# A change to a kernel

A Trainium2 kernel in Tile. Each change is traced through the code before it is run; then its result is given, and at the end why.

## The inputs

From the reference program:

~~~python
kernel_name = 'mk_conv_preact_d2_conv_nchw256_ce9baf'
def setup_inputs(seed: int = 0):
    np.random.seed(seed)
    _w = jnp.asarray
    def _rec_inputs():
        import jax
        import jax.numpy as jnp
        _gk = jax.random.key(seed)
        x = -0.0003929 + 0.9999 * jax.random.normal(jax.random.fold_in(_gk, 1), (16, 256, 64, 64), jnp.float32)
        return x
    x = _rec_inputs()
    def _L0_conv_setup():
        import jax, jax.numpy as jnp
        import numpy as np
        DIM = 256
        HEADS = 4
        HEAD_DIM = 32
        HIDDEN = HEADS * HEAD_DIM
        EPS = 1e-12
        def rmsnorm(x, g):
            n = jnp.sqrt(jnp.sum(x * x, axis=1, keepdims=True))
            return x / jnp.maximum(n, EPS) * g * jnp.sqrt(jnp.float32(x.shape[1]))
        key = jax.random.key(seed)
        k1, k2, k3 = jax.random.split(key, 3)
        b, h, w = (16, 64, 64)
        x = jax.random.normal(k1, (b, DIM, h, w), dtype=jnp.float32)
        w_qkv = jax.random.normal(k2, (3 * HIDDEN, DIM), dtype=jnp.float32) / np.sqrt(DIM)
        w_out = jax.random.normal(k3, (DIM, HIDDEN), dtype=jnp.float32) / np.sqrt(HIDDEN)
        return {'x': x, 'g_norm': jnp.ones((1, DIM, 1, 1), jnp.float32), 'w_qkv': w_qkv, 'w_out': w_out, 'b_out': jnp.zeros((DIM,), jnp.float32), 'g_out': jnp.ones((1, DIM, 1, 1), jnp.float32)}
    _L0_conv_all = _L0_conv_setup()
    _L0_conv_in = {k: v for k, v in _L0_conv_all.items() if k in ('g_norm', 'w_qkv', 'w_out', 'b_out', 'g_out', )}
    del _L0_conv_all
    def _L1_conv_setup():
        import jax, jax.numpy as jnp
        import numpy as np
        from jax import lax
        B, C, H, W = (32, 256, 64, 64)
        E, K = (4, 2)
        TEMP = 2.0
        def _expert(x, dw_k, dw_b, pw_k, pw_b):
            h = lax.conv_general_dilated(x, dw_k, window_strides=(1, 1), padding='SAME', feature_group_count=x.shape[1], dimension_numbers=('NCHW', 'OIHW', 'NCHW'))
            h = h + dw_b[None, :, None, None]
            h = jax.nn.gelu(h, approximate=False)
            h = jnp.einsum('bchw,oc->bohw', h, pw_k) + pw_b[None, :, None, None]
            return h
        key = jax.random.key(seed)
        ks = jax.random.split(key, 7)
        x = jax.random.normal(ks[0], (B, C, H, W), dtype=jnp.float32)
        router_w = jax.random.normal(ks[1], (E, C), dtype=jnp.float32) / np.sqrt(C)
        router_b = jnp.zeros((E,), dtype=jnp.float32)
        dw_w = jax.random.normal(ks[2], (E, C, 1, 3, 3), dtype=jnp.float32) / 3.0
        dw_b = jax.random.normal(ks[3], (E, C), dtype=jnp.float32) * 0.01
        pw_w = jax.random.normal(ks[4], (E, C, C), dtype=jnp.float32) / np.sqrt(C)
        pw_b = jax.random.normal(ks[5], (E, C), dtype=jnp.float32) * 0.01
        return {'x': x, 'router_w': router_w, 'router_b': router_b, 'dw_w': dw_w, 'dw_b': dw_b, 'pw_w': pw_w, 'pw_b': pw_b}
    _L1_conv_all = _L1_conv_setup()
    _L1_conv_in = {k: v for k, v in _L1_conv_all.items() if k in ('router_w', 'router_b', 'dw_w', 'dw_b', 'pw_w', 'pw_b', )}
    del _L1_conv_all
    return {
        "x": x,
        "L0_conv_g_norm": _L0_conv_in["g_norm"],
        "L0_conv_w_qkv": _L0_conv_in["w_qkv"],
        "L0_conv_w_out": _L0_conv_in["w_out"],
        "L0_conv_b_out": _L0_conv_in["b_out"],
        "L0_conv_g_out": _L0_conv_in["g_out"],
        "L1_conv_router_w": _L1_conv_in["router_w"],
        "L1_conv_router_b": _L1_conv_in["router_b"],
        "L1_conv_dw_w": _L1_conv_in["dw_w"],
        "L1_conv_dw_b": _L1_conv_in["dw_b"],
        "L1_conv_pw_w": _L1_conv_in["pw_w"],
        "L1_conv_pw_b": _L1_conv_in["pw_b"],
    }
~~~

## The kernel

This version passes the check below. Parts that the changes do not touch are left out, as marked.

~~~python
import math
from contextlib import ExitStack
from functools import partial
import concourse.bass as bass
import concourse.tile as tile
from concourse import mybir
from concourse._compat import with_exitstack
from concourse.masks import make_identity
FP = mybir.dt.float32
AF = mybir.ActivationFunctionType
ALU = mybir.AluOpType
AX = mybir.AxisListType
PSUM = bass.MemoryType.PSUM
P = 128
NB = 16
C = 256
KH = 2
H = W = 64
NT = H * W
NH, HD = 4, 32
HID = NH * HD
NE = 4
# ... lines 23 to 27 left out
NG = 8
GT = NT // NG
NC = NT // P
CG = GT // P
GRP = 8
QKVW = 3 * HID + 1
GN_EPS = 1e-5
TAKEN = -3e38
SIDE_PACE = 1.8
RMS_EPS2 = 1e-24
NPC = 8
CH = P // NPC
CGR = P // CH
PW = W + 2
QA = QR // 2
PC = PW // 2
FC = 4 * (QA + 1) * PC
# ... lines 45 to 56 stand in the diff
    "experts": 8, "pick_rows": 1, "pick_row_bias": 1, "weigh": 1, "pick_bias": 0.5,
    "taps": 1, "taps_g": 0.5, "pick0": 0.5, "pw1": 11, "pick1": 0.5, "psp": 11,
# ... lines 59 to 64 stand in the diff
    nc = tc.nc
    const = ctx.enter_context(tc.tile_pool(name="const", bufs=1))
    work = ctx.enter_context(tc.tile_pool(name="work", bufs=2))
    small = ctx.enter_context(tc.tile_pool(name="small", bufs=3))
    banks = ctx.enter_context(tc.tile_pool(name="banks", bufs=7, space=PSUM))
    pcx = ctx.enter_context(tc.tile_pool(name="pcx", bufs=1, space=PSUM))
    hbm = ctx.enter_context(tc.tile_pool(name="hbm", bufs=2, space=bass.MemoryType.DRAM))
    ring = [const.tile([P, KH, 2, GT], FP, name=f"ring_{i}") for i in range(NRING)]
    def x1(b, g):
        n = b * NG + g
        return ring[n // 2 % NRING][:, :, n % 2]
    def x1c(b, j):
        return ring[(b * NQ + j) % NRING].rearrange("p k h t -> p k (h t)")
    def cols(ap, b, g):
        return ap[b].rearrange("(k p) t -> p k t", p=P)[:, :, g * GT : (g + 1) * GT]
    def load_x1(b, g):
        for k in range(KH):
            nc.sync.dma_start(out=x1(b, g)[:, k], in_=cols(x, b, g)[:, k])
    for g in range(NG):
        load_x1(0, g)
    ident = const.tile([P, P], FP, name="ident")
    make_identity(nc, ident)
    ones = const.tile([P, P], FP, name="ones")
    nc.gpsimd.memset(ones, 1.0)
# ... lines 89 to 105 left out
    hmask = block_mask("hmask", HD, HD ** -0.5)
# ... lines 107 to 114 left out
    nc.vector.tensor_reduce(piece, ident.rearrange("p (v c) -> p v c", c=CH), AX.X, ALU.add)
    chan = const.tile([P, CH], FP, name="chan")
    nc.vector.tensor_reduce(chan, ident.rearrange("p (v c) -> p c v", c=CH), AX.X, ALU.add)
# ... lines 118 to 122 left out
    nc.scalar.dma_start(out=bout, in_=b_out.to_broadcast([P, C]))
# ... lines 124 to 130 left out
    nc.scalar.dma_start(out=rb, in_=router_b.to_broadcast([P, NE]))
# ... lines 132 to 139 left out
    dwc = const.tile([P, CGR, NE, 9], FP, name="dwc")
    btab = const.tile([P, CGR, NE], FP, name="btab")
# ... lines 142 to 147 left out
    tab = const.tile([P, CGR, 2, 2, 2, NE], FP, name="tab")
    nc.gpsimd.memset(tab, 0.0)
    for o in range(2):
        for d in range(2):
            for p in range(2):
                for v in range(NPC):
                    ky, kx = v // 2 - o, 2 * d + 1 - v % 2 - p
                    if 0 <= ky <= 2 and 0 <= kx <= 2:
                        dst = tab[:, :, d, o, p]
                        nc.vector.scalar_tensor_tensor(
                            dst, dwc[:, :, :, 3 * ky + kx], piece[:, v : v + 1], dst,
                            ALU.mult, ALU.add,
                        )
    pd0 = const.tile([P, 2, 2, QA + 1, PC], FP, name="pd0")
    nc.gpsimd.memset(pd0, 0.0)
# ... lines 163 to 171 stand in the diff
        nc.gpsimd.tensor_tensor(out_t, out_t, mhalf[:, :n], ALU.pow)
    live = {}
    def new(pool, shape, tag, *key, bufs=None):
        kw = {} if bufs is None else {"bufs": bufs}
        t = pool.tile(shape, FP, tag=tag, name="_".join([tag, *map(str, key)]), **kw)
        live[(tag, *key)] = t
        return t
    def bank(*key):
        return banks.tile([P, 512], FP, tag="bank", name="_".join(map(str, key)))
    def load_a(b, g):
        nc.sync.dma_start(out=new(work, [P, KH, GT], "xa", b, g), in_=cols(x, b, g))
    def load_b(b, g):
        nc.sync.dma_start(out=new(work, [P, KH, GT], "xb", b, g), in_=cols(x, b, g))
    def stats(b, g):
        st = live["st", b] if g else new(small, [P, KH, NG, 6], "st", b, bufs=2)
        xa = live.pop(("xa", b, g)) if b else x1(b, g)
        for k in range(KH):
            nc.vector.bn_stats(st[:, k, g], xa[:, k])
    def gn0_mean(b):
        st, mv = live.pop(("st", b)), new(small, [P, KH, 2], "mv", b, bufs=2)
        for k in range(KH):
            nc.vector.bn_aggr(mv[:, k], st[:, k].rearrange("p g s -> p (g s)"))
        live["pg", b] = pg = bank("pg", b)[:, : 2 * KH]
        nc.tensor.matmul(pg, gmean, mv.rearrange("p k s -> p (k s)"), start=True, stop=True)
    def gn0_dev(b):
        gv, mv = new(small, [P, KH, 2], "gv", b, bufs=2), live.pop(("mv", b))
        nc.vector.tensor_copy(gv.rearrange("p k s -> p (k s)"), live.pop(("pg", b)))
# ... lines 199 to 201 left out
        live["pd", b] = pd = bank("pd", b)[:, :KH]
        nc.tensor.matmul(pd, gmean, dev, start=True, stop=True)
    def gn0_scale(b):
        var = new(small, [P, KH], "var", b, bufs=2)
        nc.vector.tensor_tensor(var, live["gv", b][:, :, 1], live.pop(("pd", b)), ALU.add)
        nm = new(small, [P, KH], "nm", b, bufs=4)
        nc.vector.tensor_scalar(nm, live.pop(("gv", b))[:, :, 0], -1.0, None, ALU.mult)
        rsqrt(new(small, [P, KH], "sc", b, bufs=2), var, ALU.add, GN_EPS, ALU.mult, 1.0)
    def gn0_bias(b):
        bi = new(small, [P, KH], "bi", b, bufs=2)
        nc.vector.tensor_tensor(bi, live["nm", b], live["sc", b], ALU.mult)
# ... lines 213 to 257 stand in the diff
        return live["e", b, g][:, :, :HID].rearrange("p c (h d) -> p c h d", d=HD)
    def q_sum(b, g):
        qs = new(small, [P, CG, NH], "qs", b, g, bufs=2)
        nc.vector.tensor_reduce(qs, qheads(b, g), AX.X, ALU.add)
        nc.vector.reciprocal(qs, qs)
    def q_norm(b, g):
        q4, qs = qheads(b, g), live.pop(("qs", b, g))
        nc.gpsimd.tensor_tensor(
            q4, q4, qs.unsqueeze(3).to_broadcast([P, CG, NH, HD]), ALU.mult
        )
    def q_turn(b, g):
        pt = live["ptq", b, g] = bank("ptq", b, g)
        e = live.pop(("e", b, g))
        for c in range(CG):
            nc.tensor.transpose(pt[:, c * P : (c + 1) * P], e[:, c, :HID], ident)
    def q_keep(b, g):
        nc.scalar.copy(new(work, [P, GT], "qt", b, g, bufs=9), live.pop(("ptq", b, g)))
# ... lines 275 to 288 stand in the diff
        nc.vector.tensor_tensor(new(work, [P, C], "mw", b), live.pop(("pm", b)), bout, ALU.add)
    def attend(b, g, hf):
        po = live["po", b, g, hf] = bank("po", b, g, hf).rearrange("p (c o) -> p c o", o=C)
        qt = live["qt", b, g]
        for c in range(2):
            n = 2 * hf + c
            nc.tensor.matmul(
                po[:, c], qt[:, n * P : (n + 1) * P], live["mw", b], start=True, stop=True
            )
    def out_squares(b, g, hf):
        ss = new(small, [P, 2], "ss", b, g, hf)
        for c in range(2):
            junk = work.tile([P, GT], FP, tag="junk", name=f"junk_{b}_{g}_{hf}_{c}", bufs=1)
            nc.scalar.activation(
                junk[:, :C], live["po", b, g, hf][:, c], AF.Square, accum_out=ss[:, c : c + 1]
            )
    def out_scale(b, g, hf):
        s = new(small, [P, 2], "s", b, g, hf)
        rsqrt(s, live.pop(("ss", b, g, hf)), ALU.max, RMS_EPS2, ALU.mult, 1.0 / C)
    def out_norm(b, g, hf):
        ob = new(work, [P, 2, C], "ob", b, g, hf, bufs=3)
        s = live.pop(("s", b, g, hf))
        nc.vector.tensor_tensor(
            ob, live.pop(("po", b, g, hf)), s.unsqueeze(2).to_broadcast([P, 2, C]), ALU.mult
        )
    def out_turn(b, g, k):
        tr = live["tr", b, g, k] = bank("tr", b, g, k)
        for c in range(CG):
            nc.tensor.transpose(
                tr[:, c * P : (c + 1) * P],
                live["ob", b, g, c // 2][:, c % 2, k * P : (k + 1) * P], ident,
            )
    def out_add(b, g, k):
        if g == 0 and k == 0:
            new(small, [P, 2, KH, NG], "sm", b, bufs=2)
        xin = x1(b, g)[:, k]
        nc.vector.scalar_tensor_tensor(
            xin, live.pop(("tr", b, g, k)), gout[:, k : k + 1], xin, ALU.mult, ALU.add,
            accum_out=live["sm", b][:, 0, k, g : g + 1],
        )
    def square_sums(b, g, k):
        junk = work.tile([P, GT], FP, tag="junk", name=f"sqj_{b}_{g}_{k}", bufs=1)
        nc.scalar.activation(
            junk, x1(b, g)[:, k], AF.Square, bias=live["nm", b][:, k : k + 1],
            accum_out=live["sm", b][:, 1, k, g : g + 1],
        )
    def gn1_sums(b):
        sm = live.pop(("sm", b))
        s2 = new(small, [P, 2, KH], "s2", b, bufs=2)
        nc.vector.tensor_reduce(s2, sm, AX.X, ALU.add)
        live["pg1", b] = pg = bank("pg1", b)[:, : 2 * KH]
        nc.tensor.matmul(pg, gsum, s2.rearrange("p s k -> p (s k)"), start=True, stop=True)
    def gn1_scale(b):
        g1 = new(small, [P, 2, KH], "g1", b, bufs=2)
        nc.vector.tensor_copy(g1.rearrange("p s k -> p (s k)"), live.pop(("pg1", b)))
        d = new(small, [P, KH], "d1", b, bufs=2)
        nc.vector.tensor_tensor(d, g1[:, 0], live.pop(("nm", b)), ALU.add)
# ... lines 346 to 348 left out
        rsqrt(new(small, [P, KH], "sc1", b, bufs=2), d, ALU.add, GN_EPS, ALU.mult, 1.0)
    def router(b):
        g1, sc = live.pop(("g1", b)), live["sc1", b]
        bi = new(small, [P, KH], "bi1", b, bufs=2)
        nc.vector.scalar_tensor_tensor(bi, g1[:, 0], -1.0, sc, ALU.mult, ALU.mult)
        pl = new(small, [P, KH], "pl", b, bufs=2)
        nc.vector.scalar_tensor_tensor(
            pl, live.pop(("s2", b))[:, 0], 1.0 / NT, g1[:, 0], ALU.mult, ALU.subtract
        )
        nc.vector.tensor_tensor(pl, pl, sc, ALU.mult)
        pr = new(small, [P, KH, NE], "pr", b, bufs=2)
        nc.vector.tensor_tensor(pr, rw, pl.unsqueeze(2).to_broadcast([P, KH, NE]), ALU.mult)
        live["pz", b] = pz = bank("pz", b)[:, :NE]
        for k in range(KH):
            nc.tensor.matmul(pz, ones, pr[:, k], start=(k == 0), stop=(k == KH - 1))
    def choose(b):
        z = new(small, [P, NE], "z", b, bufs=2)
        nc.vector.tensor_tensor(z, live.pop(("pz", b)), rb, ALU.add)
# ... lines 367 to 386 left out
    def pick_taps(b):
        oh, ds = live["oh", b], new(small, [P, TOPK, 10], "ds", b, bufs=2)
        for i in range(TOPK):
            dt = new(small, [P, 10, NE], "dt", b, i, bufs=2)
            nc.vector.tensor_tensor(
                dt, dww.rearrange("p e t -> p t e"),
                oh[:, i].unsqueeze(1).to_broadcast([P, 10, NE]), ALU.mult,
            )
            nc.vector.tensor_reduce(ds[:, i], dt, AX.X, ALU.add)
    def weigh(b):
        p, oh = live.pop(("p", b)), live["oh", b]
        ow = new(small, [P, TOPK, NE], "ow", b, bufs=2)
        nc.vector.tensor_tensor(ow, oh, p.unsqueeze(1).to_broadcast([P, TOPK, NE]), ALU.mult)
        d2 = new(small, [P, 1], "d2", b, bufs=2)
        nc.vector.tensor_reduce(d2, ow, AX.XY, ALU.add)
        nc.vector.reciprocal(d2, d2)
        nc.vector.tensor_scalar(ow, ow, d2, None, ALU.mult)
    def pick_bias(b):
# ... lines 405 to 408 left out
        nc.vector.tensor_tensor(
            bp, pwb, owt.unsqueeze(1).to_broadcast([P, KH, NE]), ALU.mult
        )
        nc.vector.tensor_reduce(new(small, [P, KH], "bs", b, bufs=2), bp, AX.X, ALU.add)
    def pick_pw(b, k, i, e):
        if i == 0 and e == 0:
            new(work, [P, TOPK, C], f"pw{k}", b, bufs=1)
        dst, w = live[f"pw{k}", b][:, i], live["ow", b][:, i, e : e + 1]
        if e == 0:
            nc.vector.tensor_scalar(dst, pw[:, k, e], w, None, ALU.mult)
        else:
            nc.vector.scalar_tensor_tensor(dst, pw[:, k, e], w, dst, ALU.mult, ALU.add)
# ... lines 421 to 427 stand in the diff
        )
        nc.vector.tensor_reduce(
            wv[:, :, :, i].rearrange("p g n -> p (g n)"), wt, AX.X, ALU.add
        )
    def pick_row_bias(b):
        oh = live["oh", b]
        ohp = new(small, [P, NE], "ohp", b, bufs=1)
        nc.vector.tensor_scalar(ohp, oh[:, 0], imask[:, 0:1], None, ALU.mult)
        nc.vector.scalar_tensor_tensor(ohp, oh[:, 1], imask[:, 1:2], ohp, ALU.mult, ALU.add)
        bt = new(small, [P, CGR, NE], "bt", b, bufs=1)
        nc.vector.tensor_tensor(
            bt, btab, ohp.unsqueeze(1).to_broadcast([P, CGR, NE]), ALU.mult
        )
        nc.vector.tensor_reduce(new(small, [P, CGR], "bv", b, bufs=2), bt, AX.X, ALU.add)
    def build_taps(b, g):
        wv = live["wv", b]
        t = new(work, [P, 2 * P], f"taps{g}", b, bufs=1)
        nc.gpsimd.tensor_tensor(
            t.rearrange("p (n c) -> p n c", c=CH),
            wv[:, g].rearrange("p n i -> p (n i)").unsqueeze(2).to_broadcast([P, 16, CH]),
            chan.unsqueeze(1).to_broadcast([P, 16, CH]), ALU.mult,
        )
    def lay_pw(b):
        d = live["layp", b] = hbm.tile([P, TOPK * C], FP, tag="layp", name=f"layp_{b}")
        nc.sync.dma_start(out=d, in_=live.pop(("pw0", b)).rearrange("p i o -> p (i o)"))
    def spread_pw(b):
        d, t = live["layp", b], new(work, [P, CGR, C], "psp", b, bufs=1)
# ... lines 455 to 463 left out
    def pad0(b, j, s):
        sck, bik = scale1(b, 0)
        def put(rows, slot, n, src):
            for t in range(2):
                nc.scalar.activation(
                    pd0[:, rows, t, slot : slot + n, t : t + W // 2],
                    src.rearrange("p a (c t) -> p a c t", t=2)[:, :, :, t],
                    AF.Identity, bias=bik, scale=sck,
# ... lines 472 to 479 left out
        if s == 1:
            if j < NQ - 1:
                put(1, QA, 1, x1c(b, j + 1)[:, 0, 0:W].unsqueeze(1))
            else:
                nc.gpsimd.memset(pd0[:, 1, :, QA], 0.0)
    def lay(b, j):
        d = live["lay", b, j] = hbm.tile([P, FC], FP, tag="lay", name=f"lay_{b}_{j}")
        nc.sync.dma_start(out=d, in_=pd0.rearrange("p r s a c -> p (r s a c)"))
    def spread(b, j, g):
        d, t = live["lay", b, j], new(work, [P, QA * PC], "xr", b, j, g, bufs=12)
# ... lines 490 to 495 left out
    def pad1(b, j):
# ... lines 497 to 502 left out
        nc.scalar.activation(
            t[:, 1 : QR + 1, 1 : W + 1], x1c(b, j)[:, 1].rearrange("p (r w) -> p r w", w=W),
            AF.Identity, bias=bik, scale=sck,
        )
        if j < NQ - 1:
            nc.scalar.activation(
                t[:, QR + 1, 1 : W + 1], x1c(b, j + 1)[:, 1, 0:W],
                AF.Identity, bias=bik, scale=sck,
# ... lines 511 to 513 left out
    def conv0(b, j, g):
        if g % 2 == 0:
            live["dw", b, j, g // 2] = bank("dw", b, j, g)
        po = live["dw", b, j, g // 2][:, g % 2 * GT // 2 : (g % 2 + 1) * GT // 2]
# ... lines 518 to 523 left out
    def gelu0(b, j, g):
        po = live["dw", b, j, g // 2][:, g % 2 * GT // 2 : (g % 2 + 1) * GT // 2]
        nc.scalar.activation(
            live["xr", b, j, g][:, 0 : GT // 2], po, AF.Gelu, bias=live["bv", b][:, g : g + 1]
        )
    def start1(b, j, i):
        ds = live["ds", b]
        acc = new(work, [P, QR, W], "acc", b, j, i, bufs=3)
        nc.scalar.activation(
            acc, pd1[j % 2][:, 0:QR, 0:W], AF.Identity,
            bias=ds[:, i, 9:10], scale=ds[:, i, 0:1],
# ... lines 535 to 544 left out
    def pointwise(b, j, m, part):
        ms = slice(m * P, (m + 1) * P)
        if m == 0 and part == 0:
            live["ppw", b, j] = [bank("pw", b, j, q) for q in range(4)]
        po = [t[:, m * GT // 2 : (m + 1) * GT // 2] for t in live["ppw", b, j]]
# ... lines 550 to 557 left out
        for g in range(4 * part - 8, 4 * part - 4):
            for q in range(4):
                band = slice(q * P // 4, (q + 1) * P // 4)
                nc.tensor.matmul(
                    po[q], live["psp", b][band, g, ms], live["xr", b, j, g][band, 0 : GT // 2],
                    start=False, stop=(g == CGR - 1),
                )
    def residual(b, j, m, q):
        po = live["ppw", b, j][q][:, m * GT // 2 : (m + 1) * GT // 2]
        xo = x1c(b, j)[:, m].rearrange("p (a o c t) -> p a o c t", o=2, c=W // 2, t=2)
        xo = xo[:, :, q // 2, :, q % 2]
        nc.vector.scalar_tensor_tensor(
            xo, po.rearrange("p (a c) -> p a c", c=W // 2),
            live["bs", b][:, m : m + 1], xo, ALU.add, ALU.add,
        )
    def store(b, j, m):
# ... lines 574 to 582 stand in the diff
            t += WAIT[name]
            times[name] = t
# ... lines 585 to 608 stand in the diff
                at(t + WAIT["project_c"] * c + WAIT["evacuate"], evacuate, b, g, c)
            t += WAIT["project_c"] * (CG - 1) + WAIT["evacuate"]
            at(t + WAIT["context"], context, b, g)
# ... lines 612 to 621 stand in the diff
                t2 = chain(
                    t + WAIT["half"] * hf, ("attend0", attend, b, g, hf), ("out_sq", out_squares, b, g, hf),
                    ("out_scale", out_scale, b, g, hf), ("out_norm", out_norm, b, g, hf),
                )["out_norm"]
            for k in range(KH):
                t3 = chain(
                    t2 + WAIT["turn_k"] * k, ("out_turn", out_turn, b, g, k), ("out_add", out_add, b, g, k),
                    ("sq_sums", square_sums, b, g, k),
                )["sq_sums"]
# ... lines 631 to 636 stand in the diff
        t = chain(t, ("pick_row_bias", pick_row_bias, b), ("weigh", weigh, b), ("pick_bias", pick_bias, b))["pick_bias"]
        for g in range(CGR):
            at(E + WAIT["taps"] + WAIT["taps_g"] * g, build_taps, b, g)
        t0, t1 = t, E + WAIT["pw1"]
        for i in range(TOPK):
            for e in range(NE):
                t0 += WAIT["pick0"]
                at(t0, pick_pw, b, 0, i, e)
                at(t1, pick_pw, b, 1, i, e)
                t1 += WAIT["pick1"]
        at(t0 + 0.01, lay_pw, b)
        at(max(t0 + 0.02, E + WAIT["psp"]), spread_pw, b)
        for j in range(NQ):
            t = E + 2 * SLOT * j
            at(t - WAIT["pad1"], pad1, b, j)
            for i in range(TOPK):
                at(t + SLOT * i - WAIT["start"], start1, b, j, i)
                for n in range(8):
                    at(t + SLOT * i + n + 0.5, tap1, b, j, i, n + 1)
                at(t + SLOT * i + 7.5 + WAIT[f"gelu1_{i}"], gelu1, b, j, i)
            at(t + WAIT["pad0"], pad0, b, j, 0)
            at(t + WAIT["pad0"] + 0.01, pad0, b, j, 1)
            at(t + WAIT["pad0"] + 0.02 + WAIT["lay"], lay, b, j)
            for g in range(CGR):
                at(t + WAIT["pad0"] + 0.03 + WAIT["lay"] + WAIT["spread"] + WAIT["spread_g"] * g, spread, b, j, g)
            for g in range(0, CGR, 2):
                u = t + WAIT[f"conv{g // 2}"]
                at(u, conv0, b, j, g)
                at(u, conv0, b, j, g + 1)
                at(u + WAIT["gelu0"], gelu0, b, j, g)
                at(u + WAIT["gelu0"], gelu0, b, j, g + 1)
            t += 2 * SLOT - 0.5 + WAIT["gelu1_1"] + WAIT["pointwise"]
            for m in range(KH):
                for part in range(4):
                    at(t, pointwise, b, j, m, part)
                    t += WAIT["pw_part"]
            t += WAIT["residual"]
            for m in range(KH):
                for q in range(4):
# ... lines 676 to 684 stand in the diff
    ctx: ExitStack,
    tc: tile.TileContext,
    x: bass.AP,
    g_norm: bass.AP,
    w_qkvT: bass.AP,
    w_outT: bass.AP,
    b_out: bass.AP,
    g_out: bass.AP,
    router_wT: bass.AP,
    router_b: bass.AP,
    dw: bass.AP,
    dw_b: bass.AP,
# ... lines 697 to 699 left out
):
    nc = tc.nc
    const = ctx.enter_context(tc.tile_pool(name="const", bufs=1))
    xp = ctx.enter_context(tc.tile_pool(name="xp", bufs=2 * NQ))
    big = ctx.enter_context(tc.tile_pool(name="big", bufs=1))
    work = ctx.enter_context(tc.tile_pool(name="work", bufs=2))
    small = ctx.enter_context(tc.tile_pool(name="small", bufs=3))
    pa = ctx.enter_context(tc.tile_pool(name="pa", bufs=4, space=PSUM))
    psm = ctx.enter_context(tc.tile_pool(name="psm", bufs=2, space=PSUM))
    ppw = ctx.enter_context(tc.tile_pool(name="ppw", bufs=2, space=PSUM))
    ident = const.tile([P, P], FP, name="ident")
    make_identity(nc, ident)
    ones = const.tile([P, P], FP, name="ones")
    nc.gpsimd.memset(ones, 1.0)
# ... lines 714 to 728 left out
    hmask = block_mask("hmask", HD, HD ** -0.5)
# ... lines 730 to 737 left out
    def load(b):
        j = len(xq[b])
        t = xp.tile([P, KH, QT], FP, tag="xq", name=f"x_{b}_{j}")
        nc.sync.dma_start(out=t, in_=rows(x, b, j))
        xq[b].append(t)
    for _ in range(NQ):
        load(0)
    wqkv = const.tile([P, KH, 3 * HID], FP, name="wqkv")
    nc.scalar.dma_start(out=wqkv, in_=w_qkvT.rearrange("(k p) o -> p k o", p=P))
# ... lines 747 to 751 left out
    nc.scalar.dma_start(out=bout, in_=b_out.to_broadcast([P, C]))
# ... lines 753 to 757 left out
    nc.scalar.dma_start(out=rb, in_=router_b.to_broadcast([P, NE]))
# ... lines 759 to 767 left out
    for k in range(KH):
        nc.vector.tensor_scalar(wqkv[:, k], wqkv[:, k], gn_w[:, k : k + 1], None, ALU.mult)
    def rsqrt(out_t, in_ap, op0, s0, op1, s1):
        n = out_t.shape[-1]
        nc.vector.tensor_scalar(out_t, in_ap, s0, s1, op0, op1)
        nc.gpsimd.tensor_tensor(out_t, out_t, mhalf[:, :n], ALU.pow)
# ... lines 774 to 779 left out
    def layer0(b):
        xs = xq[b]
        def half(g):
            return xs[g // 2][:, :, (g % 2) * GT : (g % 2 + 1) * GT]
        st = small.tile([P, KH, NG, 6], FP, tag="st", name=f"st_{b}", bufs=1)
        for g in range(NG):
            while len(xs) <= g // 2:
                yield
            for k in range(KH):
                nc.vector.bn_stats(st[:, k, g], half(g)[:, k])
# ... lines 790 to 807 left out
        sc = small.tile([P, KH], FP, tag="sc", name=f"sc_{b}")
        rsqrt(sc, var, ALU.add, GN_EPS, ALU.mult, 1.0)
        yield
        bi = small.tile([P, KH], FP, tag="bi", name=f"bi_{b}")
        nc.vector.scalar_tensor_tensor(bi, gv[:, :, 0], -1.0, sc, ALU.mult, ALU.mult)
        qkv = big.tile([P, NC, QKVW], FP, tag="qkv", name=f"qkv_{b}")
        nc.gpsimd.memset(qkv[:, :, 3 * HID : QKVW], 1.0)
        xg, pss, r = {}, {}, {}
        def normalise(g):
            xg[g] = work.tile([P, KH, GT], FP, tag="g4", name=f"xg_{b}_{g}", bufs=3)
            sq = work.tile([P, KH, GT], FP, tag="sq", name=f"sq_{b}_{g}", bufs=1)
            for k in range(KH):
                nc.scalar.activation(
                    xg[g][:, k], half(g)[:, k], AF.Identity,
                    bias=bi[:, k : k + 1], scale=sc[:, k : k + 1],
                )
                nc.gpsimd.tensor_tensor(sq[:, k], xg[g][:, k], xg[g][:, k], ALU.mult)
            pss[g] = psm.tile([P, CG], FP, tag="ps", name=f"pss_{b}_{g}")
            for c in range(CG):
                for k in range(KH):
                    nc.tensor.matmul(
                        pss[g][:, c : c + 1], sq[:, k, c * P : (c + 1) * P], ones[:, 0:1],
# ... lines 830 to 832 left out
        def project(g):
            r[g] = small.tile([P, CG], FP, tag="r", name=f"r_{b}_{g}")
            rsqrt(r[g], pss.pop(g), ALU.max, RMS_EPS2, ALU.mult, 1.0 / C)
            for c in range(CG):
                pq = pa.tile([P, 512], FP, tag="pa", name=f"pq_{b}_{g}_{c}")[:, : 3 * HID]
                for k in range(KH):
                    nc.tensor.matmul(
                        pq, xg[g][:, k, c * P : (c + 1) * P], wqkv[:, k],
                        start=(k == 0), stop=(k == KH - 1),
                    )
                nc.scalar.activation(
                    qkv[:, g * CG + c, 0 : 3 * HID], pq, AF.Copy, scale=r[g][:, c : c + 1]
                )
                yield
        def qgroup(g):
            q3 = qkv[:, g * CG : (g + 1) * CG, 0:HID]
            return q3, q3.rearrange("p c (h d) -> p c h d", d=HD)
        def q_exp(g):
            q3, q4 = qgroup(g)
            qm = small.tile([P, CG, NH], FP, tag="qm", name=f"qm_{b}_{g}")
            nc.vector.tensor_reduce(qm, q4, AX.X, ALU.max)
            nc.gpsimd.tensor_tensor(
                q4, q4, qm.unsqueeze(3).to_broadcast([P, CG, NH, HD]), ALU.subtract
            )
            nc.scalar.activation(q3, q3, AF.Exp)
            yield
        def q_norm(g):
            q3, q4 = qgroup(g)
            qs = small.tile([P, CG, NH], FP, tag="qs", name=f"qs_{b}_{g}")
            nc.vector.tensor_reduce(qs, q4, AX.X, ALU.add)
            nc.vector.reciprocal(qs, qs)
            nc.gpsimd.tensor_tensor(
                q4, q4, qs.unsqueeze(3).to_broadcast([P, CG, NH, HD]), ALU.mult
            )
            yield
        yield from staged(NG, [normalise, project, q_exp, q_norm])
        kv = qkv[:, :, HID : 2 * HID]
        km = work.tile([P, P], FP, tag="km", name=f"km_{b}", bufs=1)
        nc.vector.tensor_reduce(km, kv.rearrange("p c d -> p d c"), AX.X, ALU.max)
        pk = pa.tile([P, 512], FP, tag="pa", name=f"pk_{b}")
        nc.tensor.transpose(pk[:, :P], km, ident)
# ... lines 874 to 876 left out
        dg = work.tile([P, P], FP, tag="km2", name=f"dg_{b}", bufs=1)
        nc.vector.tensor_scalar(dg, ident, mx, None, ALU.mult)
        pb = pa.tile([P, 512], FP, tag="pa", name=f"pb_{b}")
        nc.tensor.matmul(pb[:, :P], ones, dg, start=True, stop=True)
        yield
        mb = work.tile([P, P], FP, tag="km", name=f"mb_{b}", bufs=1)
        nc.vector.tensor_copy(mb, pb[:, :P])
        pc = pa.tile([P, 512], FP, tag="pa", name=f"pc_{b}")[:, : HID + 1]
        step = 4
        for i in range(0, NC, step):
            kc = kv[:, i : i + step]
            nc.gpsimd.tensor_tensor(
                kc, kc, mb.unsqueeze(1).to_broadcast([P, step, HID]), ALU.subtract
            )
            nc.scalar.activation(kc, kc, AF.Exp)
            for c in range(i, i + step):
                nc.tensor.matmul(
                    pc, qkv[:, c, HID : 2 * HID], qkv[:, c, 2 * HID : QKVW],
# ... lines 895 to 898 left out
        rec = small.tile([P, 1], FP, tag="rec", name=f"rec_{b}")
        nc.vector.reciprocal(rec, pc[:, HID : HID + 1])
        cn = work.tile([P, HID], FP, tag="km2", name=f"cn_{b}", bufs=1)
        nc.vector.scalar_tensor_tensor(cn, pc[:, :HID], rec, hmask, ALU.mult, ALU.mult)
        pt = pa.tile([P, 512], FP, tag="pa", name=f"pt_{b}")
        nc.tensor.transpose(pt[:, :P], cn, ident)
        yield
        ct = work.tile([P, HID], FP, tag="km", name=f"ct_{b}", bufs=1)
        nc.vector.tensor_copy(ct, pt[:, :P])
        pm = pa.tile([P, 512], FP, tag="pa", name=f"pm_{b}")
        nc.tensor.matmul(pm[:, :C], ct, wout, start=True, stop=True)
        yield
        mw = work.tile([P, C], FP, tag="mw", name=f"mw_{b}", bufs=1)
        nc.vector.tensor_copy(mw, pm[:, :C])
        sm = small.tile([P, KH, NG], FP, tag="sm", name=f"sm_{b}", bufs=2)
        sums[b] = sm
        qg, ob, ss = {}, {}, {}
        def q_turn(g):
            pq = pa.tile([P, 512], FP, tag="pa", name=f"ptq_{b}_{g}")
            for c in range(CG):
                nc.tensor.transpose(pq[:, c * P : (c + 1) * P], qkv[:, g * CG + c, 0:HID], ident)
            qg[g] = work.tile([P, GT], FP, tag="qg", name=f"qg_{b}_{g}", bufs=1)
            nc.scalar.copy(qg[g], pq)
            yield
        def attend(g):
            ob[g] = work.tile([P, CG, C], FP, tag="g4", name=f"ob_{b}_{g}", bufs=3)
            ss[g] = small.tile([P, CG], FP, tag="ss", name=f"ss_{b}_{g}")
            for c0 in range(0, CG, 2):
                po = pa.tile([P, 2, C], FP, tag="pa", name=f"po_{b}_{g}_{c0}")
# ... lines 928 to 932 left out
                nc.vector.tensor_tensor(
                    ob[g][:, c0 : c0 + 2], po, bout.unsqueeze(1).to_broadcast([P, 2, C]), ALU.add
                )
                for c in range(c0, c0 + 2):
                    junk = work.tile([P, C], FP, tag="sq", name=f"junk_{b}_{g}_{c}", bufs=1)
                    nc.scalar.activation(
                        junk, ob[g][:, c], AF.Square, accum_out=ss[g][:, c : c + 1]
                    )
            yield
        def add(g):
            s = small.tile([P, CG], FP, tag="s", name=f"s_{b}_{g}")
            rsqrt(s, ss.pop(g), ALU.max, RMS_EPS2, ALU.mult, 1.0 / C)
            yield
            o = ob.pop(g)
            for c in range(CG):
                nc.vector.tensor_scalar(o[:, c], o[:, c], s[:, c : c + 1], None, ALU.mult)
            for k in range(KH):
                tr = pa.tile([P, 512], FP, tag="pa", name=f"tr_{b}_{g}_{k}")
                for c in range(CG):
                    nc.tensor.transpose(
                        tr[:, c * P : (c + 1) * P], o[:, c, k * P : (k + 1) * P], ident
                    )
                xin = half(g)[:, k]
                nc.vector.scalar_tensor_tensor(
                    xin, tr, gout[:, k : k + 1], xin, ALU.mult, ALU.add,
                    accum_out=sm[:, k, g : g + 1],
                )
        yield from staged(NG, [q_turn, attend, add])
    routed = {}
    def route(b):
        xs, sm = xq[b], sums.pop(b)
# ... lines 964 to 971 left out
        vq = small.tile([P, KH, NG], FP, tag="vq", name=f"vq_{b}")
        for g in range(NG):
            for k in range(KH):
                sqj = work.tile([P, GT], FP, tag="sq", name=f"sqj_{b}_{g}_{k}", bufs=1)
                nc.scalar.activation(
                    sqj, xs[g // 2][:, k, (g % 2) * GT : (g % 2 + 1) * GT], AF.Square,
                    bias=nm[:, k : k + 1], accum_out=vq[:, k, g : g + 1],
# ... lines 979 to 983 left out
        pv = psm.tile([P, KH], FP, tag="ps", name=f"pv1_{b}")
        nc.tensor.matmul(pv, gmean, va, start=True, stop=True)
        yield
        sc = small.tile([P, KH], FP, tag="sc1", name=f"sc1_{b}")
        rsqrt(sc, pv, ALU.mult, 1.0 / NT, ALU.add, GN_EPS)
        yield
        bi = small.tile([P, KH], FP, tag="bi1", name=f"bi1_{b}")
        nc.vector.tensor_tensor(bi, nm, sc, ALU.mult)
        pl = small.tile([P, KH], FP, tag="pl", name=f"pl_{b}")
        nc.vector.tensor_tensor(pl, cm, nm, ALU.add)
        nc.vector.tensor_tensor(pl, pl, sc, ALU.mult)
# ... lines 995 to 998 left out
        for k in range(KH):
            nc.tensor.matmul(pz, ones, pr[:, k], start=(k == 0), stop=(k == KH - 1))
# ... lines 1001 to 1008 left out
        nc.scalar.activation(p, p, AF.Exp)
        oh = small.tile([P, TOPK, NE], FP, tag="oh", name=f"oh_{b}")
        top = zm
        for j in range(TOPK):
            rank = small.tile([P, NE], FP, tag="rank", name=f"rank_{b}_{j}")
# ... lines 1014 to 1021 left out
            rm = small.tile([P, 1], FP, tag="rm", name=f"rm_{b}_{j}")
# ... lines 1023 to 1027 left out
        nc.vector.reciprocal(d, d)
        nc.vector.tensor_scalar(p, p, d, None, ALU.mult)
        ow = small.tile([P, TOPK, NE], FP, tag="ow", name=f"ow_{b}")
        nc.vector.tensor_tensor(ow, oh, p.unsqueeze(1).to_broadcast([P, TOPK, NE]), ALU.mult)
        d2 = small.tile([P, 1], FP, tag="d2", name=f"d2_{b}")
        nc.vector.tensor_reduce(d2, ow, AX.XY, ALU.add)
        nc.vector.reciprocal(d2, d2)
        nc.vector.tensor_scalar(ow, ow, d2, None, ALU.mult)
        ds = small.tile([P, KH, TOPK, 10], FP, tag="ds", name=f"ds_{b}", bufs=2)
        ps = work.tile([P, KH, TOPK, C], FP, tag="pws", name=f"pws_{b}")
# ... lines 1038 to 1052 left out
        routed[b] = sc, bi, ds, ps, bs
        yield
    late = []
    def experts(b):
        xs = xq[b]
        sc, bi, ds, ps, bs = routed.pop(b)
        prev = None
        for j in range(NQ):
            pd = work.tile([P, KH, QR + 2, W + 2], FP, tag="pad", name=f"pad_{b}_{j}")
            nc.gpsimd.memset(pd[:, :, :, 0:1], 0.0)
            nc.gpsimd.memset(pd[:, :, :, W + 1 : W + 2], 0.0)
            for k in range(KH):
                sck, bik = sc[:, k : k + 1], bi[:, k : k + 1]
                nc.scalar.activation(
                    pd[:, k, 1 : QR + 1, 1 : W + 1],
                    xs[j][:, k].rearrange("p (r w) -> p r w", w=W),
                    AF.Identity, bias=bik, scale=sck,
                )
                if j < NQ - 1:
                    nc.scalar.activation(
                        pd[:, k, QR + 1, 1 : W + 1], xs[j + 1][:, k, 0:W],
                        AF.Identity, bias=bik, scale=sck,
# ... lines 1075 to 1084 left out
            def start(k, i):
                acc = work.tile([P, QR, W], FP, tag="acc", name=f"acc_{b}_{j}_{k}_{i}", bufs=6)
                nc.scalar.activation(
                    acc, win(k, 0), AF.Identity,
                    bias=ds[:, k, i, 9:10], scale=ds[:, k, i, 0:1],
# ... lines 1090 to 1136 left out
        for _ in range(NQ):
            load(1)
    for _ in prepare(0):
        pass
    for b in range(NB):
        side = prepare(b + 1) if b + 1 < NB else iter(())
        pace = 0.0
        for _ in experts(b):
# ... lines 1145 to 1151 left out
        for _ in side:
# ... lines 1153 to 1155 left out
def block_kernel(ctx, tc, x, g_norm, w_qkvT, *weights_and_out):
    nc = tc.nc
    head = ctx.enter_context(tc.tile_pool(name="head", bufs=1))
    wqkv = head.tile([P, KH, 3 * HID], FP, name="wqkv_n")
# ... lines 1160 to 1165 left out
    with ExitStack() as tmp:
        tp = tmp.enter_context(tc.tile_pool(name="tmp", bufs=1))
# ... lines 1168 to 1170 left out
        sq = tp.tile([P, KH, 2 * HID], FP, name="sq_n")
# ... lines 1172 to 1183 left out
def kernel(**inputs):
# ... lines 1185 to 1204 left out
    arrays, args = {}, []
    for name, v in ins.items():
        v = np.ascontiguousarray(v)
        arrays[f"in_{name}"] = v
        args.append(
            nc.dram_tensor(f"in_{name}", v.shape, mybir.dt.from_np(v.dtype), kind="ExternalInput").ap()
        )
    args.append(nc.dram_tensor("out_0", (NB, C, NT), FP, kind="ExternalOutput").ap())
# ... lines 1213 to 1216 left out
~~~

## The check

Each version is built for the chip and then run in the instruction-level simulator with its race detector on. The run must end, and the outputs must be finite and agree with the reference within bounds. A version can fail by a data race, a semaphore race, a deadlock, NaN or inf, wrong values, a read of memory that it has not written, or a refusal by the build. The simulator fills memory that was never written with NaN and refuses most reads of bytes that still belong to an earlier tile. Tile gives a tile its slot at its first write; tiles of one tag take their slots in the order in which the code first writes them, while other ready work may be reordered; a deadlock over slots is found when the kernel is built.

## Change 1, to the kernel above

~~~diff
--- before.py
+++ after.py
@@ -45,12 +45,12 @@
 NRING = 7
 SLOT = 8
 PERIOD = SLOT * NG
-LOGIT_CAP = 60.0
+LOGIT_CAP = 48.0
 WAIT = {
     "load_a": 8, "mean": 1, "dev": 1, "scale": 1, "bias": 1,
-    "norm": 2, "load_b": 6, "norm0": 0, "norm1": 1, "add_sq": 1, "sum_sq": 1.5, "token": 0.5,
+    "norm": 2, "load_b": 6, "norm0": 0, "norm1": 1, "turn_x": 0.5, "x_sq": 0.4, "x_half": 0.5, "x_keep": 0.5, "token": 0.4, "log": 1,
     "project": 2, "project_c": 0.5, "evacuate": 0.7, "context": 1.5, "q_sum": 1, "q_norm": 1,
-    "q_turn": 2, "q_keep": 1, "mix_a": 1, "mix_b": 1, "mix_c": 1,
+    "q_turn": 2, "q_keep": 1, "mix_a": 1, "mix_v": 1, "mix_b": 1, "mix_c": 1,
     "attend": 3, "load_x1": 4, "attend0": 0, "half": 1, "out_sq": 0.9, "out_scale": 1.1, "out_norm": 1,
     "turn_k": 0.5, "out_turn": 1, "out_add": 1, "sq_sums": 1,
     "sums1": 1, "scale1": 1, "router": 1, "choose": 1, "pick_taps": 1,
@@ -59,6 +59,7 @@
     "pad1": 3, "start": 1, "gelu1_0": 4, "gelu1_1": 0.4, "pad0": 3, "lay": 0.5, "spread": 1, "spread_g": 0.25,
     "conv0": 11, "conv1": 12, "conv2": 15, "conv3": 16, "gelu0": 0.8,
     "pointwise": 1, "pw_part": 1, "residual": 0.3, "residual_q": 0.25,
+    "in0": 1, "q0": 4, "out0": 4, "gap1": 20, "in1": 4, "q1": 6, "out1": 6,
 }
 @with_exitstack
 def pipelined_path(ctx, tc, wqkv, x, w_outT, b_out, g_out, router_wT, router_b, dw, dw_b, pwT, pw_b, out):
@@ -163,9 +164,7 @@
     pd1 = [const.tile([P, QR + 2, PW], FP, name=f"pd1_{i}") for i in range(2)]
     for t in pd1:
         nc.gpsimd.memset(t, 0.0)
-    vr = [const.tile([P, CG, HID + 1], FP, name=f"vr_{i}") for i in range(2)]
-    for t in vr:
-        nc.gpsimd.memset(t, 1.0)
+    xt = [const.tile([P, CG, C + 1], FP, name=f"xt_{i}") for i in range(2)]
     def rsqrt(out_t, in_ap, op0, s0, op1, s1):
         n = out_t.shape[-1]
         nc.vector.tensor_scalar(out_t, in_ap, s0, s1, op0, op1)
@@ -213,45 +212,56 @@
     def norm(b, g, k):
         if k == 0:
             new(work, [P, KH, GT], "xg", b, g)
-            new(work, [P, KH, GT], "sq", b, g, bufs=1)
         xb = live["xb", b, g] if b else x1(b, g)
         bi, sc = live["bi", b][:, k : k + 1], live["sc", b][:, k : k + 1]
         nc.scalar.activation(live["xg", b, g][:, k], xb[:, k], AF.Identity, bias=bi, scale=sc)
-        nc.scalar.activation(live["sq", b, g][:, k], xb[:, k], AF.Square, bias=bi, scale=sc)
-    def add_squares(b, g):
-        sq = live["sq", b, g]
-        nc.gpsimd.tensor_tensor(sq[:, 0], sq[:, 0], sq[:, 1], ALU.add)
-    def sum_squares(b, g):
-        sq = live.pop(("sq", b, g))
-        live["pss", b, g] = pss = bank("pss", b, g)[:, :CG]
-        for c in range(CG):
-            nc.tensor.matmul(
-                pss[:, c : c + 1], sq[:, 0, c * P : (c + 1) * P], ones[:, 0:1],
-                start=True, stop=True,
-            )
+    def turn_x(b, g, hf):
+        px = live["px", b, g, hf] = bank("px", b, g, hf).rearrange("p (c n) -> p c n", n=C)
+        for c in range(2):
+            n = 2 * hf + c
+            for k in range(KH):
+                nc.tensor.transpose(
+                    px[:, c, k * P : (k + 1) * P], live["xg", b, g][:, k, n * P : (n + 1) * P], ident
+                )
+    def x_squares(b, g, hf):
+        ss = live["tss", b, g] if hf else new(small, [P, CG], "tss", b, g)
+        for c in range(2):
+            junk = work.tile([P, GT], FP, tag="junk", name=f"jx_{b}_{g}_{hf}_{c}", bufs=1)
+            nc.scalar.activation(
+                junk[:, :C], live["px", b, g, hf][:, c], AF.Square,
+                accum_out=ss[:, 2 * hf + c : 2 * hf + c + 1],
+            )
+    def x_keep(b, g, hf):
+        nc.scalar.copy(xt[g % 2][:, 2 * hf : 2 * hf + 2, :C], live.pop(("px", b, g, hf)))
     def token_scale(b, g):
         r = new(small, [P, CG], "r", b, g)
-        rsqrt(r, live.pop(("pss", b, g)), ALU.max, RMS_EPS2, ALU.mult, 1.0 / C)
+        rsqrt(r, live.pop(("tss", b, g)), ALU.max, RMS_EPS2, ALU.mult, 1.0 / C)
+    def token_log(b, g):
+        nc.scalar.activation(new(small, [P, CG], "lr", b, g), live["r", b, g], AF.Ln)
+        nc.vector.reciprocal(xt[g % 2][:, :, C], live["r", b, g])
     def project(b, g, c):
-        pq = live["pq", b, g, c] = bank("pq", b, g, c)[:, : 3 * HID]
+        if c % 2 == 0:
+            live["pq", b, g, c // 2] = bank("pq", b, g, c).rearrange("p (c n) -> p c n", n=2 * HID)
+        pq = live["pq", b, g, c // 2][:, c % 2]
         xg = live["xg", b, g]
         for k in range(KH):
             nc.tensor.matmul(
-                pq, xg[:, k, c * P : (c + 1) * P], wqkv[:, k],
+                pq, xg[:, k, c * P : (c + 1) * P], wqkv[:, k, : 2 * HID],
                 start=(k == 0), stop=(k == KH - 1),
             )
     def evacuate(b, g, c):
         if c == 0:
             new(work, [P, CG, 2 * HID], "e", b, g)
-        pq, r = live.pop(("pq", b, g, c)), live["r", b, g][:, c : c + 1]
-        nc.scalar.activation(live["e", b, g][:, c], pq[:, : 2 * HID], AF.Exp, scale=r)
-        nc.scalar.activation(vr[g % 2][:, c, :HID], pq[:, 2 * HID :], AF.Copy, scale=r)
+        r, lr = live["r", b, g][:, c : c + 1], live["lr", b, g][:, c : c + 1]
+        nc.scalar.activation(
+            live["e", b, g][:, c], live["pq", b, g, c // 2][:, c % 2], AF.Exp, scale=r, bias=lr
+        )
     def context(b, g):
         if g == 0:
-            live["pc", b] = pcx.tile([P, HID + 1], FP, tag="pc", name=f"pc_{b}")
+            live["pc", b] = pcx.tile([P, C + 1], FP, tag="pc", name=f"pc_{b}")
         for c in range(CG):
             nc.tensor.matmul(
-                live["pc", b], live["e", b, g][:, c, HID:], vr[g % 2][:, c],
+                live["pc", b], live["e", b, g][:, c, HID:], xt[g % 2][:, c],
                 start=(g == 0 and c == 0), stop=(g == NG - 1 and c == CG - 1),
             )
     def qheads(b, g):
@@ -275,14 +285,24 @@
     def mix_a(b):
         pc = live.pop(("pc", b))
         rec = new(small, [P, 1], "rec", b, bufs=2)
-        nc.vector.reciprocal(rec, pc[:, HID : HID + 1])
-        cn = new(work, [P, HID], "cn", b, bufs=1)
-        nc.vector.scalar_tensor_tensor(cn, pc[:, :HID], rec, hmask, ALU.mult, ALU.mult)
-        pt = live["pt", b] = bank("pt", b)[:, :P]
-        nc.tensor.transpose(pt, cn, ident)
+        nc.vector.reciprocal(rec, pc[:, C : C + 1])
+        cn = new(work, [P, C], "cn", b, bufs=1)
+        nc.vector.tensor_scalar(cn, pc[:, :C], rec, None, ALU.mult)
+        pt = live["pt", b] = bank("pt", b)[:, :C]
+        for k in range(KH):
+            nc.tensor.transpose(pt[:, k * P : (k + 1) * P], cn[:, k * P : (k + 1) * P], ident)
+    def mix_v(b):
+        cx = work.tile([P, C], FP, tag="cn", name=f"cx_{b}", bufs=1)
+        nc.vector.tensor_copy(cx, live.pop(("pt", b)))
+        pv = live["pv", b] = bank("pv", b)[:, :HID]
+        for k in range(KH):
+            nc.tensor.matmul(
+                pv, wqkv[:, k, 2 * HID :], cx[:, k * P : (k + 1) * P],
+                start=(k == 0), stop=(k == KH - 1),
+            )
     def mix_b(b):
-        ct = new(work, [P, HID], "ct", b, bufs=1)
-        nc.vector.tensor_copy(ct, live.pop(("pt", b)))
+        ct = work.tile([P, CGR * 8 * NE], FP, tag="wt", name=f"ct_{b}", bufs=1)[:, :HID]
+        nc.vector.tensor_tensor(ct, live.pop(("pv", b)), hmask, ALU.mult)
         pm = live["pm", b] = bank("pm", b)[:, :C]
         nc.tensor.matmul(pm, ct, wout, start=True, stop=True)
     def mix_c(b):
@@ -421,7 +441,8 @@
     def pick_rows(b, i):
         oh = live["oh", b]
         wv = live["wv", b] if i else new(small, [P, CGR, 8, TOPK], "wv", b, bufs=1)
-        wt = new(work, [P, CGR * 8, NE], "wt", b, i, bufs=1)
+        wt = work.tile([P, CGR * 8 * NE], FP, tag="wt", name=f"wt_{b}_{i}", bufs=1)
+        wt = wt.rearrange("p (n e) -> p n e", e=NE)
         nc.vector.tensor_tensor(
             wt, tab.rearrange("p g d o q e -> p (g d o q) e"),
             oh[:, i].unsqueeze(1).to_broadcast([P, CGR * 8, NE]), ALU.mult,
@@ -574,9 +595,9 @@
         nc.sync.dma_start(
             out=out[b, m * P : (m + 1) * P, j * QT : (j + 1) * QT], in_=x1c(b, j)[:, m]
         )
-    events = []
+    events, sample = [], []
     def at(t, f, *args):
-        events.append((t, len(events), f, args))
+        sample.append((t, len(sample), f, args))
     def chain(t, *steps):
         times = {}
         for name, f, *args in steps:
@@ -585,24 +606,27 @@
             at(t, f, *args)
         return times
     for b in range(NB):
-        T = PERIOD * b
+        in_slot, q_slot, out_slot = [WAIT[f"{s}{b}"] for s in ("in", "q", "out")] if b < 2 else [SLOT] * 3
+        T = 0
         for g in range(NG):
-            t = T + SLOT * g
+            t = T + in_slot * g
             if b:
                 at(t - WAIT["load_a"], load_a, b, g)
             at(t, stats, b, g)
-        t = T + SLOT * (NG - 1)
+        t = T + in_slot * (NG - 1)
         t = chain(t, ("mean", gn0_mean, b), ("dev", gn0_dev, b), ("scale", gn0_scale, b),
                   ("bias", gn0_bias, b))["bias"]
         first_norm = t + WAIT["norm"]
         for g in range(NG):
-            t = first_norm + SLOT * g
+            t = first_norm + q_slot * g
             if b:
                 at(t - WAIT["load_b"], load_b, b, g)
-            t = chain(
-                t, ("norm0", norm, b, g, 0), ("norm1", norm, b, g, 1), ("add_sq", add_squares, b, g),
-                ("sum_sq", sum_squares, b, g), ("token", token_scale, b, g),
-            )["token"]
+            t = chain(t, ("norm0", norm, b, g, 0), ("norm1", norm, b, g, 1))["norm1"]
+            for hf in range(2):
+                w = WAIT["x_half"] * hf
+                t2 = chain(t + w, ("turn_x", turn_x, b, g, hf), ("x_sq", x_squares, b, g, hf))["x_sq"]
+                at(t2 + WAIT["x_keep"], x_keep, b, g, hf)
+            t = chain(t2, ("token", token_scale, b, g), ("log", token_log, b, g))["log"]
             t += WAIT["project"]
             for c in range(CG):
                 at(t + WAIT["project_c"] * c, project, b, g, c)
@@ -612,10 +636,10 @@
             last_context = t + WAIT["context"]
             chain(t, ("q_sum", q_sum, b, g), ("q_norm", q_norm, b, g), ("q_turn", q_turn, b, g),
                   ("q_keep", q_keep, b, g))
-        t = chain(last_context, ("mix_a", mix_a, b), ("mix_b", mix_b, b), ("mix_c", mix_c, b))["mix_c"]
+        t = chain(last_context, ("mix_a", mix_a, b), ("mix_v", mix_v, b), ("mix_b", mix_b, b), ("mix_c", mix_c, b))["mix_c"]
         first_out = t + WAIT["attend"]
         for g in range(NG):
-            t = first_out + SLOT * g
+            t = first_out + out_slot * g
             if b:
                 at(t - WAIT["load_x1"], load_x1, b, g)
             for hf in range(2):
@@ -631,6 +655,7 @@
         R = chain(t3, ("sums1", gn1_sums, b), ("scale1", gn1_scale, b), ("router", router, b),
                   ("choose", choose, b), ("pick_taps", pick_taps, b))["pick_taps"]
         E = R + WAIT["experts"]
+        start = E if b == 0 else start + PERIOD + (WAIT["gap1"] if b == 1 else 0)
         t = R
         for i in range(TOPK):
             t = chain(t, ("pick_rows", pick_rows, b, i))["pick_rows"]
@@ -676,9 +701,11 @@
                     at(t, residual, b, j, m, q)
                     t += WAIT["residual_q"]
                 at(t, store, b, j, m)
-    events.sort(key=lambda e: e[:2])
+        events += [(start - E + t, b, n, f, args) for t, n, f, args in sample]
+        sample.clear()
+    events.sort(key=lambda e: e[:3])
     with tc.manual_schedule():
-        for _, _, f, args in events:
+        for _, _, _, f, args in events:
             f(*args)
 @with_exitstack
 def general_path(
~~~

### Trace

1. The diff, in order.
- `LOGIT_CAP` goes from 60 to 48. `WAIT` loses the square-sum entries and gains `turn_x`, `x_sq`, `x_half`, `x_keep`, `log`, `mix_v`, and per-sample slots `in0/q0/out0`, `in1/q1/out1`, `gap1`.
- `vr` with its memset goes; two const buffers `xt` [P, CG, 257] arrive, with no memset.
- Squares now come from transposed x in bank `px`, with accumulators in `tss`; `x_keep` copies to `xt`; `token_log` writes `lr` and column 256 of `xt`.
- `project` puts two 256-column groups in one bank; `evacuate` uses a bias; `context` accumulates [P, 257] in `pcx`.
- `mix_a`, `mix_v`, `mix_b` apply the V weights after the context; `cx` shares tag `cn`, `ct` shares tag `wt`.
- Event times become relative to a sample and are shifted by `start - E`, and samples 0 and 1 get shorter slots.

2. Is the algebra kept? `evacuate` computes exp(r·k + ln r) = r·exp(r·k). Against column `:C` of `xt` this gives the sum of exp·r·x; against column C, holding 1/r, it gives the sum of exp. The q half carries the same factor r per token, and `q_sum` with the reciprocal cancels it. `r` is a positive power, so `AF.Ln` is finite. Closed.

3. Do the mix shapes agree? `cn` is [d, 256]; two transposes fill `pt` with [c, d] blocks at columns 0:128 and 128:256. `pv` contracts channels over k = 0, 1 and yields [e, d]. `hmask` is a block mask and symmetric, `ct` is [e, d], and `ct.T @ wout` is [d, 256] as before. `cx` reuses the one `cn` slot, but its write follows the transposes that read `cn`. `ct` takes 128 of the 256 floats of `wt` (CGR·8·NE = 8·8·4). Shapes and slots hold here.

4. PSUM use. `px` is 2·256 = 512 fp32, one bank. `project` c = 1 starts after c = 0's two matmuls, so its `start` clears bits of a finished group; the Trainium skill's PSUM page says that clearing touches bits and not data. `evacuate` of c = 0 stands at +0.7, after project c = 1 at +0.5, and Tile's bank tracking orders the two engines. `pc` is 257 fp32, below 512. Operands are legal: ScalarE and VectorE read PSUM and write SBUF.

5. Is `xt` complete before `context` in one sample? From norm0 at n: norm1 n+1; `turn_x` n+1.5 and n+2.0; `x_sq` n+1.9 and n+2.4; `x_keep` n+2.4 and n+2.9; token n+2.8; log n+3.8; project n+5.8 to n+7.3; evacuate n+6.5 to n+8.0; context n+9.5. All 257 columns are written before the read.

6. Reuse of `xt[g % 2]` within sample 0, with q slot 4: group g+2 first writes at n+8+2.4 = n+10.4, after context at n+9.5. Column C is rewritten at n+11.8. Closed by 0.9 units for the shortest slot; slots 6 and 8 are wider.

7. What about two samples at once? The absolute times need E. Let S = in + q + out slots.
- First norm is 7·in + 4 + 2 = 7·in + 6.
- Last context is 7·in + 7·q + 15.5; four mix steps and `attend` 3 give first_out = 7·in + 7·q + 22.5.
- Last group: half 1, out_sq 0.9, out_scale 1.1, out_norm 1, turn_k 0.5, then 1+1+1, so +7.5; R adds 5; E adds 8.
- E = 7·S + 43.
Sample 0: S = 9, E = 106. Sample 1: S = 16, E = 155. Sample 2 and on: S = 24, E = 211.

8. Shifts. `start` is 106 for b = 0, 106 + 64 + 20 = 190 for b = 1, 254 for b = 2, 318 for b = 3. The shift `start - E` is 0, 35, 43, 107.
- Sample 0 norms: 13 to 41; contexts 22.5 to 50.5.
- Sample 1 norms: 35 + 34 = 69, then every 6, up to 111; contexts 78.5 to 120.5; `mix_a` at 121.5.
- Sample 2 norms: 43 + 62 = 105, then every 8; contexts from 114.5.
- Sample 3 norms: from 169, after sample 2's last at 161.
So samples 1 and 2 overlap in the q phase by more than a group; pairs 0–1 and 2–3 do not.

9. Does the overlap harm `pc`? The pool is `pcx` with `bufs=1`, and `context` with g = 0 creates the tile. `context(2, 0)` is issued at 114.5. `context(1, 7)` is issued at 120.5 and still writes `pc_1`, and `mix_a(1)` at 121.5 reads it. The first write of `pc_2` must wait for the release of `pc_1`, which depends on those later accessors. The events are emitted sorted inside `with tc.manual_schedule():`, so the TensorE matmuls of `context(1, 7)` stand behind those of `context(2, 0)`. TensorE waits for a slot that only its own later instructions can free. That is a cycle.

10. Could a tie or hidden line move this? The sort key is time, then sample, then number; 114.5 against 120.5 is no tie. The constants in E and `start` (`experts` 8, `gap1` 20, slots 4, 6, 6) are all printed, as are the chains. Only the inner workings of `manual_schedule` are not printed; if it let context(1, 7) go first, the cycle would vanish.

11. Does `xt` survive the overlap? Norm of (1, 6) is at 69 + 36 = 105, the same time as (2, 0), and both use `xt[0]`. `x_keep(1, 6, 0)` and `x_keep(2, 0, 0)` both stand at 107.4, sample 1 first by the key, while `context(1, 6)` stands at 114.5. It would read sample 2's x and 1/r against sample 1's `e`. Tile orders these accesses, so there is no race, but the values would be wrong. This is a second fault, visible only if the kernel gets built.

12. Other tags in the overlap: `xa` has two slots, with loads (1, 2) and (2, 0) at 35; their stats on VectorE come in the same order as the loads, so the waits resolve. `e` of (1, 7) starts at 117.5, after `q_turn` of (1, 6) and (2, 0) at 117. Neither adds a cycle.

13. Weighing. The algebra, shapes and PSUM groups hold. The new timing lets sample 2 enter its context phase before sample 1 leaves it. The single `pcx` slot then makes a wait on later work of the same queue, fixed by the manual order and met while the kernel is being built. Mixed `xt` contents would follow as wrong values only if that were passed. The forecast is a slot deadlock.

Verdict before the run: it deadlocks (chance of passing: 5 in 100).

### Result

The version deadlocked.

~~~text
DeadlockException: Deadlock detected!
Tile pc_2_1916 (needed by I-1917, InstMatmult from kernel.py::263) is waiting for a slot of tag 'pc' of pool 'pcx' (bufs=1); all of that tag's slots are held by pc_1_1162.
If the tiles on a line above must be live at the same time, raise bufs= for their tag or give some of them another tag.
  line 1240, in kernel: with tile_.TileContext(nc) as tc:
~~~

## Trying a fix

Step 9 found this fault: `pc_2_1916`, wanted by I-1917 in `context(2, 0)`, needs the one `pcx` slot that `pc_1_1162` keeps until `mix_a(1)`. `"out1": 6` sets it off; 8, the steady slot, moves sample 1's contexts 14 earlier and also cures step 11.

~~~diff
--- before.py
+++ after.py
@@ -60,5 +60,5 @@
     "conv0": 11, "conv1": 12, "conv2": 15, "conv3": 16, "gelu0": 0.8,
     "pointwise": 1, "pw_part": 1, "residual": 0.3, "residual_q": 0.25,
-    "in0": 1, "q0": 4, "out0": 4, "gap1": 20, "in1": 4, "q1": 6, "out1": 6,
+    "in0": 1, "q0": 4, "out0": 4, "gap1": 20, "in1": 4, "q1": 6, "out1": 8,
 }
 @with_exitstack
~~~

E of sample 1 becomes 169 and its shift 21. Its last context stands at 106.5 and `mix_a(1)` at 107.5, before `context(2, 0)` at 114.5; `x_keep(2, 1, 0)` at 115.4 follows `context(1, 7)`. Sample 0 still leaves `pcx` first, at 51.5 against 64.5. The risk is the seven banks: `pw`, `po` and `px` together ask for eight near 123, though ScalarE can free one without later TensorE work. Untested numerics also remain. Chance of passing: 77 in 100.

The patched version passed the check.

The run confirms that one slot value clears the deadlock with `pcx` still at one slot, and the outputs agree with the reference; the patched version was not run on a chip. The patch cures the fault for the check. It gives up the shorter output slot of sample 1 and the overlap of its context phase with sample 2's. A later start for sample 2 would be another place to mend. The step 11 fault and the bank count were not run alone.

## Why change 1 failed

The rule is the slot rule stated with the check: a tile gets its slot at its first write, and under `bufs=1` that write waits for the last use of the tile before it. The wait can end only if neither that last use nor anything it depends on stands behind the waiting write in its engine's order. Here the last use of `pc_1` is the read by VectorE in `mix_a(1)`; it needs the matmuls of `context(1, 7)`, and those stand behind `context(2, 0)` on TensorE. The event sort under `tc.manual_schedule()` fixes that order.

The old kernel had `T = PERIOD * b` and `SLOT * g` for every sample, which put the next sample's first context 8 units after the last one and 7 after `mix_a`.

On a chip. The build stops while the instructions are being ordered, so no program exists and nothing reaches a chip.

On a chip. The build stops while the instructions are being ordered, so no program exists and nothing reaches a chip.

The trace in hindsight. The forecast of the trace was right. Step 9 decided it, on the times of step 8, which recount exactly. The message settles the doubt of step 10, whether `manual_schedule` might let `context(1, 7)` go first: it did not. Step 12 tested `xa` and `e` but left out `xg`, so it does not clear every tag. The fault of step 11 stands in the code of the failing version but was never run. In the patched version `context(1, 6)` stands at 100.5, before `x_keep(2, 0, 0)` at 107.4, so that fault is gone by the same edit. The pass also bears out the algebra and shapes of steps 2 and 3 within the bounds.

To carry over. When a change gives pipelined samples unequal slots or shifts under a manual schedule, compute for each neighbouring pair when the later sample first writes each tile that must take a slot from the earlier one, whatever `bufs` is, and when the earlier one last uses that slot. A wait that this leaves is a deadlock if the last use, or work that it depends on, stands behind the waiting write. Do the same for constant buffers chosen by `g % 2`, which carry no sample in their index.
